# A change to a kernel

A Trainium2 kernel in raw Bass. Each change is traced through the code before it is run; then its result is given, and at the end why.

## The inputs

From the reference program:

~~~python
kernel_name = 'mk_xattn_ffn_d1_seqx_r4_0a30d2'
~~~

The reference program's inputs, by name, type and shape:

~~~text
x: float32 [128, 128, 256]
ctx_1024: float32 [128, 128, 256]
L0_xattn_wq: float32 [256, 256]
L0_xattn_wk: float32 [256, 256]
L0_xattn_wv: float32 [256, 256]
L0_xattn_wo: float32 [256, 256]
L0_ffn_W_in: float32 [256, 1024]
L0_ffn_b_in: float32 [1024]
L0_ffn_W_out: float32 [1024, 256]
L0_ffn_b_out: float32 [256]
~~~

## The kernel

This version passes the check below. Parts that the changes do not touch are left out, as marked.

~~~python
from contextlib import ExitStack
import concourse.bass as bass
from concourse import mybir
ALU = mybir.AluOpType
ACT = mybir.ActivationFunctionType
F32 = mybir.dt.float32
F16 = mybir.dt.float16
I16 = mybir.dt.int16
I32 = mybir.dt.int32
U32 = mybir.dt.uint32
AX_X = mybir.AxisListType.X
AX_XY = mybir.AxisListType.XY
RMAX = bass.bass_isa.ReduceOp.max
P = 128
HD = 16
# ... lines 16 to 24 stand in the diff
EPS = 1e-5
# ... lines 26 to 37 stand in the diff
    f = np.arange(NF)
    table = np.zeros((P, C_ALL), np.float64)
    angle = 2 * np.pi * np.outer(t, f) / P
    table[:, C_DFT:C_DFT + NF] = np.cos(angle)
    table[:, C_DFT + NF:C_DFT + P] = -np.sin(angle)
    table[:, C_DFT + NF] = np.cos(np.pi * t)
    cos = 2 * np.cos(angle.T) / P
# ... lines 45 to 64 stand in the diff
    FC = FF // P
    PAIRS = B // 2
    QUADS = B // 4
# ... lines 68 to 70 left out
    x1_v = x1_dram.rearrange("(n b) l d -> n l b d", b=2)
    x1_q = x1_dram.rearrange("(n b) l d -> n l b d", b=4)
    out_q = out.rearrange("(n b) l d -> n l b d", b=4)
    with ExitStack() as ctx:
        def sb(name, shape, dt):
            return ctx.enter_context(nc.sbuf_tensor(name, shape, dt))
        def sem(name):
            return ctx.enter_context(nc.semaphore(name))
        cst = sb("cst", [P, C_ALL], F32)
        dft = cst[:, C_DFT:C_DFT + P]
        ident = cst[:, C_ID:C_ID + P]
        mask = cst[:, C_MASK:C_MASK + P]
        low = cst[:, C_LOW:C_LOW + 1]
# ... lines 84 to 90 stand in the diff
        xq = xnt[:, :, :, :, :].bitcast(F16).rearrange("p n c b l -> p (n c b l)").rearrange(
            "p (q s c t) -> p q s c t", q=QUADS, s=2, c=DC)
        b_in_sb = sb("b_in_sb", [P, FC], F32)
        b_out_sb = sb("b_out_sb", [P, D], F32)
        xmax = sb("xmax", [P, PAIRS], F32)
# ... lines 96 to 99 left out
        wout_up = sb("wout_up", [P, FC], F32)
        wout_rel = sb("wout_rel", [P, FC], F32)
        z_scale = sb("z_scale", [P, FC], F32)
# ... lines 103 to 109 stand in the diff
            a = at[0]
            at[0] += n * words
            assert at[0] <= ARENA
# ... lines 113 to 133 stand in the diff
        ex = cut(2, 16, SMALL)
        head_dim = cut(1, 16, SMALL)[0]
        head_dim_i = head_dim.bitcast(I32)
        shift = cut(1, 16, SMALL)[0]
        ssum = cut(1, 4, ("p (g k) -> p g k", dict(g=4)))[0]
# ... lines 139 to 145 stand in the diff
        mv1 = cut(2, 4, PAIR)
        mv2 = cut(2, 4, PAIR)
        rs1 = cut(2, 2, ("p (b d) -> p b d", dict(b=2)))
        rs2 = cut(2, 2, ("p (b d) -> p b d", dict(b=2)))
# ... lines 150 to 161 stand in the diff
        hq = [v.bitcast(I16) for v in cut(2, 256, ("p (k) -> p k", {}))]
        gbuf = [v.bitcast(F16).rearrange("p (s f t) -> p s f t", s=2, f=FC)
                for v in cut(2, FC * 512, ("p (k) -> p k", {}))]
        yq = cut(1, 2048, ("p (m b d) -> p m b d", dict(m=2, b=4)))[0]
        bank = [ctx.enter_context(nc.psum_tensor(f"bank{n}", [P, 512], F32)) for n in range(8)]
        four = lambda n: bank[n][:, :].rearrange("p (c b l) -> p c b l", c=2, b=2)
        freq = lambda n: bank[n][:, :].rearrange("p (c r b f) -> p c r b f", c=2, r=2, b=2)
        pair = lambda n: bank[n][:, :].rearrange("p (b d) -> p b d", b=2)
        names = """const_in weights_in w_in_loaded ffn_in w_in_rounded w_in_back w_in_ready
# ... lines 171 to 185 stand in the diff
            if isinstance(n, int) and n <= 0:
                return
            eng.wait_ge(s, n)
        def upto(n):
            return min(n, PAIRS) if isinstance(n, int) else n
        s_passed = sem("s_passed")
        def wait_apart(eng, s, n):
# ... lines 193 to 210 stand in the diff
            sp.dma_start(w_in_raw, w_in.rearrange("(c p) d -> p c d", p=P)).then_inc(S["w_in_loaded"], 16)
            sp.dma_start(cst[:, :], table).then_inc(S["const_in"], 16)
            sp.dma_start(w_out_raw, w_out.rearrange("(c p) n -> p c n", p=P)).then_inc(S["ffn_in"], 16)
            def rows(v, p):
                if isinstance(p, int):
                    return v[p]
# ... lines 217 to 245 stand in the diff
                wait(sp, s_out[m], 16 * ((q - m) // 2) if isinstance(q, int) else (q - m) * 8)
                sp.dma_start(yq[:, m, :, :], rows(x1_q, q)).then_inc(s_x1_ld[m], 16)
            def store(q, m):
                wait(sp, S["c_out"], q + 1)
                sp.dma_start(rows(out_q, q), yq[:, m, :, :]).then_inc(s_out[m], 16)
# ... lines 251 to 258 left out
            for m in range(2):
                sp.wait_ge(s_out[m], 16 * (QUADS // 2))
        @block.tensor
        def _(pe):
            pe.wait_ge(S["const_in"], 16)
            pe.wait_ge(S["w_in_rounded"], 1)
            for f in range(FC):
# ... lines 266 to 275 stand in the diff
                wait(pe, S["cf_out"], p)
                for c in range(DC):
                    for b in range(2):
                        last = nc.tensor.matmul(freq(1)[:, c, :, b, :], cin[m][:, b, c * P:(c + 1) * P], dft, start=True, stop=True)
                last.then_inc(S["front_cf"], 1)
# ... lines 281 to 321 stand in the diff
                wait(pe, S["vt_out"], p + 1)
                wait(pe, S["xnt_out"], p - 1)
                for c in range(DC):
                    for b in range(2):
# ... lines 326 to 365 stand in the diff
            pe.wait_ge(S["xnt_out"], PAIRS)
            def hidden(q, f, b):
# ... lines 368 to 399 left out
            quad(QUADS, 0, False, True)
        @block.scalar
# ... lines 402 to 407 stand in the diff
            last.then_inc(S["w_in_ready"], 1)
            act.wait_ge(S["w_in_ready"], 2)
            def normalize(dst, src, rs, nm, done):
                for b in range(2):
# ... lines 412 to 465 stand in the diff
            steps(act, step)
            act.wait_ge(S["x_scale"], 1)
            def gelu(dst, b, f, done):
                nc.scalar.activation(dst, bank[b][:, :], ACT.Gelu, bias=b_in_sb[:, f:f + 1],
                                     scale=z_scale[:, f:f + 1]).then_inc(S[done], 1)
# ... lines 471 to 489 left out
        def _(pool):
            pool.wait_ge(S["wo_chain"], 1)
            nc.gpsimd.partition_all_reduce(wo_top, wo_part, P, RMAX).then_inc(S["wtop_all"], 1)
            pool.wait_ge(S["w_in_ready"], 2)
            nc.gpsimd.memset(half, -0.5).then_inc(S["half_ready"], 1)
            pool.wait_ge(S["half_ready"], 1)
            def rstd(p, m, mv, rs, nm, stats, chain, taken, done):
                pool.wait_ge(S[stats], p + 1)
                wait_apart(pool, S[stats], p + 1)
                if not isinstance(p, int) or p > 1:
                    wait_apart(pool, S[taken], p - 1)
                nc.gpsimd.tensor_scalar(nm[m], mv[m][:, :, 0:1], -1.0, None, ALU.mult)
                nc.gpsimd.tensor_scalar(rs[m], mv[m][:, :, 1:2], EPS, None, ALU.add).then_inc(S[chain], 1)
                pool.wait_ge(S[chain], p * 2 + 1)
                nc.gpsimd.tensor_tensor(rs[m], rs[m], half, ALU.pow).then_inc(S[chain], 1)
# ... lines 505 to 518 stand in the diff
            nc.gpsimd.partition_all_reduce(x_amax, xm_part, P, RMAX).then_inc(S["xmax_all"], 1)
            pool.wait_ge(S["hmax_part"], 1)
            nc.gpsimd.partition_all_reduce(h_amax, hm_part, P, RMAX).then_inc(S["hmax_all"], 1)
            def bias(q, m):
                wait(pool, s_x1_ld[m], 16 * ((q - m) // 2 + 1) if isinstance(q, int) else (q - m) * 8 + 16)
                nc.gpsimd.tensor_tensor(yq[:, m, :, :], yq[:, m, :, :], b_out_sb[:, :].unsqueeze(1).broadcast_to([P, 4, D]),
                                        ALU.add).then_inc(S["c_x1b"], 1)
# ... lines 526 to 529 left out
        def _(dve):
            V = nc.vector
            chain = [0]
            def link(ins):
                chain[0] += 1
                ins.then_inc(S["w_chain"], 1)
                dve.wait_ge(S["w_chain"], chain[0])
            def round_rows(raw, top_, up, ints):
# ... lines 538 to 540 left out
                link(V.tensor_scalar(up[:, :], up[:, :], INT8, None, ALU.mult))
                link(V.tensor_tensor(ints, raw, up[:, :].unsqueeze(2).broadcast_to([P, FC, D]), ALU.mult))
# ... lines 543 to 548 stand in the diff
            V.tensor_reduce(wo_part, wout_max[:, :], AX_X, ALU.max).then_inc(S["wo_chain"], 1)
            for f in range(FC // 2, FC):
                dve.wait_ge(S["w_in_back"], f + 1)
                last = V.tensor_copy(win16[:, :, f * P:(f + 1) * P], bank[f][:, 0:D].rearrange("p (c e) -> p c e", c=DC))
            last.then_inc(S["w_in_ready"], 1)
            dve.wait_ge(S["wtop_all"], 1)
            link(V.reciprocal(wo_topr, wo_top))
            link(V.tensor_scalar(wout_rel[:, :], wout_max[:, :], wo_topr, None, ALU.mult))
# ... lines 557 to 563 stand in the diff
                last.then_inc(S["ln_chain"], 1)
                wait_apart(dve, S["ln_chain"], t + 1)
                if not isinstance(t, int) or t > 1:
                    wait_apart(dve, S["rstd1"], t - 1)
                for b in range(2):
                    last = V.bn_aggr(mv1[m][:, b, :], st1[:, b, :])
                last.then_inc(S["ln1_stats"], 1)
            def select(p, n):
                m = n % 2
                dve.wait_ge(S["hd_done"], p + 1)
                V.tensor_tensor(hot, cst[:, C_IOTA:C_IOTA + HD].unsqueeze(1).unsqueeze(3).broadcast_to([P, 4, HD, KTOP]),
                                head_dim_i.unsqueeze(2).broadcast_to([P, 4, HD, KTOP]), ALU.is_equal).then_inc(S["w_chain"], 1)
                dve.wait_ge(S["exp_done"], p + 1)
                V.tensor_reduce(ssum[:, :, 0:1], ex[m], AX_X, ALU.add).then_inc(S["w_chain"], 1)
                dve.wait_ge(S["w_chain"], p * 5 + (base + 1))
                V.tensor_tensor(wsel, hot, ex[m].unsqueeze(2).broadcast_to([P, 4, HD, KTOP]), ALU.mult).then_inc(S["w_chain"], 1)
                dve.wait_ge(S["w_chain"], p * 5 + (base + 2))
# ... lines 581 to 599 stand in the diff
                V.tensor_tensor(prod[:, 1, :, :], qs[:, 1:3, :], ps, ALU.mult).then_inc(S["terms_done"], 1)
# ... lines 601 to 616 stand in the diff
                    wait_apart(dve, S["rstd2"], p - 1)
                for b in range(2):
                    last = V.bn_aggr(mv2[m][:, b, :], st2[:, b, :])
# ... lines 620 to 626 stand in the diff
                for g in range(4):
# ... lines 628 to 633 stand in the diff
                last.then_inc(S["top_done"], 1)
                dve.wait_ge(S["top_done"], p + 1)
                V.scalar_tensor_tensor(head_dim_i, lag[m][:, :, 0:KTOP], -1.0, low.unsqueeze(1).broadcast_to([P, 4, KTOP]),
                                       ALU.mult, ALU.add).then_inc(S["sc_top"], 1)
                dve.wait_ge(S["sc_top"], p * 2 + 2)
# ... lines 639 to 658 stand in the diff
                sc[0] += 1
                ins.then_inc(S["sc_chain"], 1)
                dve.wait_ge(S["sc_chain"], sc[0])
            dve.wait_ge(S["xmax_part"], PAIRS)
# ... lines 663 to 668 left out
            V.tensor_scalar(z_scale[:, :], z_scale[:, :], 1.0 / INT16, None, ALU.mult).then_inc(S["x_scale"], 1)
            def round_x(q):
                src = xnt[:, bass.ds(q * 2, 2), :, :, :].rearrange("p n c b l -> p c n (b l)")
                wait(dve, S["xlo_done"], q)
                V.tensor_scalar(xi, src, x_up, None, ALU.mult).then_inc(S["xi_done"], 1)
# ... lines 674 to 677 left out
                V.tensor_tensor(xq[:, bass.ds(q, 1), 1, :, :].rearrange("p q c t -> p (q c t)"),
                                xi.rearrange("p c n t -> p (c n t)"),
                                xq[:, bass.ds(q, 1), 0, :, :].rearrange("p q c t -> p (q c t)"),
                                ALU.subtract).then_inc(S["xlo_done"], 1)
            dve.wait_ge(S["xnt_out"], PAIRS)
            round_x(0)
            V.engine_nop().then_inc(S["b_max"], 4)
            def largest(q):
                for f in range(FC):
                    dve.wait_ge(S["b_gelu"], q * FC + (f + 1 + FC))
                    V.tensor_reduce(hmax[:, bass.ds(q, 1), f], hid[f % 4], AX_X, ALU.max, apply_absolute_value=True).then_inc(S["b_max"], 1)
# ... lines 689 to 693 left out
            V.tensor_reduce(hm_part, hmax[:, :, :], AX_XY, ALU.max).then_inc(S["hmax_part"], 1)
# ... lines 695 to 699 left out
            V.tensor_scalar(h_up, h_up, INT16, None, ALU.mult).then_inc(S["h_scale"], 1)
            dve.wait_ge(S["h_scale"], 1)
            def round_h(q, m):
                for f in range(FC):
                    dve.wait_ge(S["c_gelu"], q * FC + (f + 1))
                    V.tensor_scalar(hq[f % 2], hid[f % 4], h_up, None, ALU.mult).then_inc(S["c_hq"], 1)
# ... lines 706 to 708 left out
                    V.tensor_scalar(gbuf[m][:, 0, f, :], hq[f % 2], wout_rel[:, f:f + 1], None, ALU.mult).then_inc(S["c_hi"], 1)
                    dve.wait_ge(S["c_hi"], q * FC + (f + 1))
                    V.scalar_tensor_tensor(gbuf[m][:, 1, f, :], hq[f % 2], wout_rel[:, f:f + 1], gbuf[m][:, 0, f, :],
                                           ALU.mult, ALU.subtract).then_inc(S["c_lo"], 1)
            def finish(q, m):
                dve.wait_ge(S["c_x1b"], q + 1)
                for k in range(4):
# ... lines 716 to 723 stand in the diff
            with dve.Fori(1, QUADS // 2) as i:
                round_h(i * 2, 0)
# ... lines 726 to 731 left out
def kernel(**inputs):
# ... lines 733 to 737 left out
    arrays, args = {}, []
# ... lines 739 to 741 left out
    for name in _INS:
# ... lines 743 to 745 left out
        if name[-2:] in ("wq", "wk", "wv"):
            a = a.reshape(2 * P, NH, 2, HD).transpose(0, 2, 3, 1).reshape(a.shape)
# ... lines 748 to 756 stand in the diff
    xattn_ffn_kernel(nc, *args)
    return _run(nc, [arrays], core_ids=[0]).results[0]["out_0"]
~~~

## The check

Each version is built for the chip and then run in the instruction-level simulator with its race detector on. The run must end, and the outputs must be finite and agree with the reference within bounds. A version can fail by a data race, a semaphore race, a deadlock, NaN or inf, wrong values, a read of memory that it has not written, or a refusal by the build. The simulator fills memory that was never written with NaN and refuses most reads of bytes that still belong to an earlier tile. The race detector takes semaphore waits and drains, with what follows from them, as order. Queue order serves between TensorE's matmuls and transposes, except in the row-tile case below; on another engine it does not order a compute instruction's write after an earlier compute instruction's read, whatever the distance. It also counts as data races, when nothing orders them, two engines on one PSUM bank and 32-partition quadrant, reads included; two matmuls from different row tiles of one tiling mode into one bank and quadrant; and two Pool instructions in which different Q7 cores both read or both write the same 16 partitions, the cores being counted from each operand's start partition. A wait on an engine's compute instruction covers its earlier compute instructions. Most reads of SBUF or PSUM bytes last written under another tensor's name are refused, padding included.

## Change 1, to the kernel above

~~~diff
--- before.py
+++ after.py
@@ -16,9 +16,9 @@
 NH = P // HD
 NF = P // 2
 KTOP = 4
-UNROLL = 4
+UNROLL = 8
 PEELED = 8
-LAST = 4
+LAST = 5
 INT16 = 32767.0
 INT8 = 127.0
 TINY = 1e-8
@@ -26,12 +26,16 @@
 OUT_AFTER = (2, 4, 6, 7)
 C_DFT = 0
 C_INV = C_DFT + P
-C_ID = C_INV + 2 * 2 * P
+C_ID = C_INV
 C_MASK = C_ID + P
 C_IOTA = C_MASK + P
 C_LOW = C_IOTA + HD
 C_KEEP = C_LOW + 1
 C_ALL = C_KEEP + 3
+W_UP = 64.0
+Q_DOWN = 2.0 ** -16
+G_UP = P / 2.0
+CORR_UP = W_UP * W_UP * Q_DOWN * G_UP
 def constants():
     import numpy as np
     t = np.arange(P)
@@ -45,20 +49,23 @@
     sin = 2 * np.sin(angle.T) / P
     cos[0] = 1.0 / P
     sin[0] = -np.cos(np.pi * t) / P
+    inverse = np.zeros((P, 2, 2 * P))
     for n, m in enumerate((cos, -sin)):
-        at = C_INV + n * 2 * P
         for b in range(2):
-            table[b * NF:(b + 1) * NF, at + b * P:at + (b + 1) * P] = m
+            inverse[b * NF:(b + 1) * NF, n, b * P:(b + 1) * P] = m * G_UP
+    inv16 = np.zeros((P, 2, 2, 2 * P), np.float16)
+    inv16[:, 0] = inverse
+    inv16[:, 1] = inverse - inv16[:, 0]
     table[:, C_ID:C_ID + P] = np.eye(P)
     table[:, C_MASK:C_MASK + P] = (t[:, None] % NH) == (t[None, :] % NH)
     table[:, C_IOTA:C_IOTA + HD] = np.arange(HD)
     table[:, C_LOW] = t // NH + P
     keep = (t % NF != 0).astype(np.float64)
-    table[:, C_KEEP] = keep
-    table[:, C_KEEP + 1] = -keep
-    table[:, C_KEEP + 2] = 1 - keep
-    return table.astype(np.float32)
-def xattn_ffn_kernel(nc, x, ctx_in, ctx_turned, wq, wk, wv, wo, w_in, b_in, w_out, b_out, table, out, x1_dram):
+    table[:, C_KEEP] = keep * Q_DOWN
+    table[:, C_KEEP + 1] = -keep * Q_DOWN
+    table[:, C_KEEP + 2] = (1 - keep) * Q_DOWN
+    return table.astype(np.float32), inv16
+def xattn_ffn_kernel(nc, x, ctx_in, ctx_turned, wq, wk, wv, wo, w_in, b_in, w_out, b_out, table, inv_table, out, x1_dram):
     B, L, D = x.shape
     FF = w_in.shape[0]
     DC = D // P
@@ -84,7 +91,9 @@
         keep = cst[:, C_KEEP:C_KEEP + 1]
         minus_keep = cst[:, C_KEEP + 1:C_KEEP + 2]
         drop = cst[:, C_KEEP + 2:C_KEEP + 3]
-        w_attn = sb("w_attn", [P, 4, DC, D], F32)
+        wk32 = sb("wk32", [P, DC, D], F32)
+        w16 = sb("w16", [P, 2, 3, DC, D], F16)
+        inv16 = sb("inv16", [P, 2, 2, 2 * P], F16)
         win16 = sb("win16", [P, DC, FF], F16)
         wout16 = sb("wout16", [P, FC, D], F16)
         xnt = sb("xnt", [P, PAIRS, DC, 2, P], F32)
@@ -103,7 +112,7 @@
         one = sb("one", [P, 12], F32)
         x_amax, x_up, h_amax, h_up, y_scale, wo_top, wo_topr, wo_part, xm_part, hm_part = [
             one[:, n:n + 1] for n in range(10)]
-        ARENA = 14336
+        ARENA = 14700
         arena = sb("arena", [P, ARENA], F32)
         at = [0]
         def cut(n, words, shape):
@@ -113,21 +122,24 @@
             return [arena[:, a + k * words:a + (k + 1) * words].rearrange(shape[0], **shape[1]) for k in range(n)]
         PAIR = ("p (b d) -> p b d", dict(b=2))
         FOUR = ("p (c b l) -> p c b l", dict(c=2, b=2))
-        xin = cut(4, 512, PAIR)
+        xin = cut(UNROLL, 512, PAIR)
         cin = cut(2, 512, PAIR)
-        cturn = cut(2, 512, ("p (c k) -> p c k", dict(c=2)))
-        xn = cut(2, 512, PAIR)
-        x1 = cut(2, 512, PAIR)
-        xn1 = cut(2, 512, PAIR)
+        cturn = cut(1, 512, ("p (c k) -> p c k", dict(c=2)))[0]
+        xn = cut(1, 512, PAIR)[0]
+        x1 = cut(1, 512, PAIR)[0]
+        xn1 = cut(1, 512, PAIR)[0]
         FREQ = ("p (c r k) -> p c r k", dict(c=2, r=2))
         cf = cut(1, 512, FREQ)[0]
-        fx = cut(1, 512, FREQ)[0]
+        HALVES = ("p (s k) -> p s k", dict(s=2))
+        fx16 = cut(1, 512, HALVES)[0].bitcast(F16).rearrange("p s (c r k) -> p s c r k", c=2, r=2)
         qs = cut(1, 768, ("p (r e) -> p r e", dict(r=3)))[0]
         prod = cut(1, 1024, ("p (k r e) -> p k r e", dict(k=2, r=2)))[0]
-        csum = cut(1, 512, ("p (k e) -> p k e", dict(k=2)))[0]
+        csum = prod[:, :, 0, :]
+        cs16 = cut(1, 512, HALVES)[0].bitcast(F16).rearrange("p s (k e) -> p s k e", k=2)
+        ct16 = cut(1, 512, HALVES)[0].bitcast(F16).rearrange("p s (c k) -> p s c k", c=2)
         vt = cut(2, 512, FOUR)
         mt = cut(1, 512, FOUR)[0]
-        ot = cut(1, 512, FOUR)[0]
+        ot16 = cut(1, 512, HALVES)[0].bitcast(F16).rearrange("p s (c b l) -> p s c b l", c=2, b=2)
         SMALL = ("p (g k) -> p g k", dict(g=4))
         top = cut(2, 32, SMALL)
         lag = [v.bitcast(U32) for v in cut(2, 32, SMALL)]
@@ -139,7 +151,7 @@
         rsum = cut(1, 4, ("p (g k) -> p g k", dict(g=4)))[0]
         hot = cut(1, 256, ("p (g r k) -> p g r k", dict(g=4, r=HD)))[0]
         wsel = cut(1, 256, ("p (g r k) -> p g r k", dict(g=4, r=HD)))[0]
-        w16 = cut(1, 64, ("p (g r) -> p g r", dict(g=4)))[0]
+        wmix = cut(1, 64, ("p (g r) -> p g r", dict(g=4)))[0]
         wrep = cut(1, 512, ("p (g r h) -> p g r h", dict(g=4, r=HD)))[0]
         st1 = cut(1, 12, PAIR)[0]
         st2 = cut(1, 12, PAIR)[0]
@@ -150,12 +162,13 @@
         nm1 = cut(2, 2, ("p (b d) -> p b d", dict(b=2)))
         nm2 = cut(2, 2, ("p (b d) -> p b d", dict(b=2)))
         half = cut(1, 2, ("p (b d) -> p b d", dict(b=2)))[0]
-        RAW = 8 * 512
-        w_in_raw = arena[:, RAW:RAW + FC * D].rearrange("p (c d) -> p c d", c=FC)
-        w_out_raw = arena[:, RAW + 2048:RAW + 4096].rearrange("p (c n) -> p c n", c=FC)
-        w_in_i = arena[:, RAW + 4096:RAW + 5120].bitcast(I16).rearrange("p (c d) -> p c d", c=FC)
-        w_out_i = arena[:, RAW + 5120:RAW + 6144].bitcast(I16).rearrange("p (c d) -> p c d", c=FC)
-        w_in_qt = arena[:, RAW + 6144:RAW + 8192].rearrange("p (c d) -> p c d", c=FC)
+        raw = xnt[:, :, :, :, :].rearrange("p n c b l -> p (n c b l)")[:, PAIRS * 512 - 9728:PAIRS * 512]
+        w_in_raw = raw[:, 0:2048].rearrange("p (c d) -> p c d", c=FC)
+        w_out_raw = raw[:, 2048:4096].rearrange("p (c n) -> p c n", c=FC)
+        w_in_i = raw[:, 4096:5120].bitcast(I16).rearrange("p (c d) -> p c d", c=FC)
+        w_out_i = raw[:, 5120:6144].bitcast(I16).rearrange("p (c d) -> p c d", c=FC)
+        w_in_qt = raw[:, 6144:8192].rearrange("p (c d) -> p c d", c=FC)
+        w_attn_raw = raw[:, 8192:9728].rearrange("p (w c n) -> p w c n", w=3, c=DC)
         at = [0]
         xi = cut(1, 512, ("p (k) -> p k", {}))[0].bitcast(I16).rearrange("p (c n t) -> p c n t", c=2, n=2)
         hid = cut(4, 512, ("p (k) -> p k", {}))
@@ -171,15 +184,15 @@
             half_ready p1 p2 rstd1 rstd2 ln1 ln1_stats ln2_stats front_cf front_fx
             cf_out fx_out v_done k_done q_done vt_out q_out q_patched terms_done sums_done inv_done
             sc_top hd_done top_done shift_done exp_done w16_done wrep_done mt_done mt_out ot_done
-            ot_out y_done x1_done xn1_done xnt_done xnt_out xmax_part x_chain w_chain ln_chain
+            ot_out ot_low fx_low sum_high cs_ready ct_high ct_ready w_high w_split y_done x1_done xn1_done xnt_done xnt_out xmax_part x_chain w_chain ln_chain
             wo_chain sc_chain xmax_all xmax_done x_scale wtop_all xi_done xhi_done xlo_done b_mm
             b_gelu b_max hmax_part hmax_all h_scale c_mm c_gelu c_hq c_hi c_lo c_y c_x1b
             c_out""".split()
         S = {n: sem("s_" + n) for n in names}
-        s_x_in = [sem(f"s_x_in{n}") for n in range(4)]
-        s_t_in = [sem(f"s_t_in{n}") for n in range(2)]
+        s_x_in = [sem(f"s_x_in{n}") for n in range(UNROLL)]
+        s_t_in = sem("s_t_in")
         s_c_in = [sem(f"s_c_in{n}") for n in range(2)]
-        s_x1_st = [sem(f"s_x1_st{n}") for n in range(2)]
+        s_x1_st = sem("s_x1_st")
         s_x1_ld = [sem(f"s_x1_ld{n}") for n in range(2)]
         s_out = [sem(f"s_out{n}") for n in range(2)]
         def wait(eng, s, n):
@@ -193,18 +206,20 @@
             eng.wait_ge(s, n)
             if not isinstance(n, int):
                 eng.sem_inc(s_passed, 1)
-        def steps(eng, step):
+        def steps(eng, step, last=LAST):
             for t in range(PEELED):
                 step(t, t % UNROLL)
             with eng.Fori(PEELED // UNROLL, PAIRS // UNROLL) as j:
                 for k in range(UNROLL):
                     step(j * UNROLL + k, k)
-            for t in range(PAIRS, PAIRS + LAST):
+            for t in range(PAIRS, PAIRS + last):
                 step(t, t % UNROLL)
         def active(t, lagged):
             if isinstance(t, int):
                 return 0 <= t - lagged < PAIRS
             return True
+        def landed(t, n):
+            return 16 * (t // 2 + 1) if isinstance(t, int) else (t - n % 2) * 8 + 16
         block = ctx.enter_context(nc.Block())
         @block.sync
         def _(sp):
@@ -217,29 +232,38 @@
                 names = "abcde"[:len(v.shape) - 1]
                 return v[(bass.ds(p, 1),) + (slice(None),) * (len(v.shape) - 1)].rearrange(
                     f"n {' '.join(names)} -> (n {names[0]}) {' '.join(names[1:])}")
-            def load(t, n):
-                wait(sp, S["x1_done"], t - 3)
+            def load_x(t, n):
+                wait(sp, S["x1_done"], t - (UNROLL - 1))
                 sp.dma_start(xin[n], rows(x_v, t)).then_inc(s_x_in[n], 16)
+            def load_context(t, n):
                 wait(sp, S["front_cf"], t - 1)
                 sp.dma_start(cin[n % 2], rows(c_v, t)).then_inc(s_c_in[n % 2], 16)
-                wait(sp, S["v_done"], t - 1)
-                sp.dma_start(cturn[n % 2], rows(ctx_turned, t)).then_inc(s_t_in[n % 2], 16)
-            load(0, 0)
-            for n, w in enumerate((wq, wk, wv, wo)):
-                sp.dma_start(w_attn[:, n, :, :], w.rearrange("(c p) n -> p c n", p=P)).then_inc(S["weights_in"], 16)
-            load(1, 1)
+            def load_turned(p):
+                wait(sp, S["ct_ready"], p)
+                sp.dma_start(cturn, rows(ctx_turned, p)).then_inc(s_t_in, 16)
+            load_x(0, 0)
+            load_context(0, 0)
+            sp.dma_start(wk32[:, :, :], wk.rearrange("(c p) n -> p c n", p=P)).then_inc(S["weights_in"], 16)
+            for n, w in enumerate((wq, wv, wo)):
+                sp.dma_start(w_attn_raw[:, n, :, :], w.rearrange("(c p) n -> p c n", p=P)).then_inc(S["weights_in"], 16)
+            sp.dma_start(inv16[:, :, :, :], inv_table).then_inc(S["weights_in"], 16)
+            load_x(1, 1)
+            load_context(1, 1)
             sp.dma_start(b_in_sb[:, :], b_in.rearrange("(c p) -> p c", p=P), allow_slow_non_contiguous=True).then_inc(S["ffn_in"], 16)
             sp.dma_start(b_out_sb[:, :], b_out.rearrange("(a n) -> a n", a=1).broadcast_to([P, D])).then_inc(S["ffn_in"], 16)
             def step(t, n):
                 if active(t, 0) and not (isinstance(t, int) and t < 2):
-                    load(t, n)
-                if active(t, 4):
-                    p, m = t - 4, n % 2
+                    load_x(t, n)
+                if active(t, 1) and not (isinstance(t, int) and t < 3):
+                    load_context(t - 1, n - 1)
+                if active(t, 2):
+                    load_turned(t - 2)
+                if active(t, LAST + 1):
+                    p = t - (LAST + 1)
                     wait(sp, S["x1_done"], p + 1)
-                    sp.dma_start(rows(x1_v, p), x1[m]).then_inc(s_x1_st[m], 16)
-            steps(sp, step)
-            for m in range(2):
-                sp.wait_ge(s_x1_st[m], 16 * (PAIRS // 2))
+                    sp.dma_start(rows(x1_v, p), x1).then_inc(s_x1_st, 16)
+            steps(sp, step, LAST + 1)
+            sp.wait_ge(s_x1_st, 16 * PAIRS)
             sp.wait_ge(S["rstd2"], PAIRS)
             sp.wait_ge(S["xnt_out"], PAIRS)
             def load_x1(q, m):
@@ -266,10 +290,10 @@
                 for c in range(DC):
                     last = nc.tensor.transpose(bank[f][:, c * P:(c + 1) * P], w_in_qt[:, f, c * P:(c + 1) * P], ident)
                 last.then_inc(S["w_in_back"], 1)
-            pe.wait_ge(S["weights_in"], 64)
+            pe.wait_ge(S["weights_in"], 80)
+            pe.wait_ge(S["w_split"], 1)
             pe.wait_ge(S["w_in_ready"], 2)
-            def landed(t, n):
-                return 16 * (t // 2 + 1) if isinstance(t, int) else (t - n % 2) * 8 + 16
+            PARTS = ((0, 0), (1, 0), (0, 1))
             def dft_context(p, n):
                 m = n % 2
                 wait(pe, s_c_in[m], landed(p, n))
@@ -281,41 +305,50 @@
             def dft_norm(p, n):
                 m = n % 2
                 wait(pe, S["ln1"], p + 1)
-                wait(pe, S["mt_out"], p - 1)
+                wait(pe, S["fx_low"], p)
                 for c in range(DC):
                     for b in range(2):
-                        last = nc.tensor.matmul(freq(2)[:, c, :, b, :], xn[m][:, b, c * P:(c + 1) * P], dft, start=True, stop=True)
+                        last = nc.tensor.matmul(freq(2)[:, c, :, b, :], xn[:, b, c * P:(c + 1) * P], dft, start=True, stop=True)
                 last.then_inc(S["front_fx"], 1)
-            def project(p, b_, src, ready, w, taken, done):
-                wait(pe, S[ready], p + 1)
-                wait(pe, S[taken], p)
+            def project_k(p):
+                wait(pe, S["cf_out"], p + 1)
+                wait(pe, S["terms_done"], p)
                 for r in range(2):
                     for c in range(DC):
-                        last = nc.tensor.matmul(bank[b_][:, r * D:(r + 1) * D], src[:, c, r, :],
-                                                w_attn[:, w, c, :], start=c == 0, stop=c == DC - 1)
-                last.then_inc(S[done], 1)
+                        last = nc.tensor.matmul(bank[3][:, r * D:(r + 1) * D], cf[:, c, r, :], wk32[:, c, :],
+                                                start=c == 0, stop=c == DC - 1)
+                last.then_inc(S["k_done"], 1)
+            def project_q(p):
+                wait(pe, S["fx_low"], p + 1)
+                wait(pe, S["q_patched"], p)
+                for r in range(2):
+                    for c in range(DC):
+                        for n, (i, j) in enumerate(PARTS):
+                            last = nc.tensor.matmul(bank[4][:, r * D:(r + 1) * D], fx16[:, i, c, r, :], w16[:, j, 0, c, :],
+                                                    start=c == 0 and n == 0, stop=c == DC - 1 and n == 2)
+                last.then_inc(S["q_done"], 1)
             def project_v(p, n):
-                m = n % 2
-                wait(pe, s_t_in[m], landed(p, n))
+                wait(pe, S["ct_ready"], p + 1)
                 wait(pe, S["vt_out"], p)
                 for e in range(DC):
                     for c in range(DC):
-                        last = nc.tensor.matmul(bank[6][:, e * D:(e + 1) * D], w_attn[:, 2, c, e * P:(e + 1) * P],
-                                                cturn[m][:, c, :], start=c == 0, stop=c == DC - 1)
+                        for k, (i, j) in enumerate(PARTS):
+                            last = nc.tensor.matmul(bank[6][:, e * D:(e + 1) * D], w16[:, j, 1, c, e * P:(e + 1) * P],
+                                                    ct16[:, i, c, :], start=c == 0 and k == 0, stop=c == DC - 1 and k == 2)
                 last.then_inc(S["v_done"], 1)
             def mixing(p):
                 wait(pe, S["wrep_done"], p + 1)
-                wait(pe, S["fx_out"], upto(p + 2))
+                wait(pe, S["x1_done"], p)
                 for c in range(DC):
                     for b in range(2):
-                        last = nc.tensor.transpose(four(2)[:, c, b, :], wrep[:, 2 * c + b, :, :].rearrange("p r h -> p (r h)"), ident)
+                        last = nc.tensor.transpose(four(0)[:, c, b, :], wrep[:, 2 * c + b, :, :].rearrange("p r h -> p (r h)"), ident)
                 last.then_inc(S["mt_done"], 1)
             def turn_ln2(p, n):
                 wait(pe, S["xn1_done"], p + 1)
-                wait(pe, S["ot_out"], upto(p + 2))
+                wait(pe, S["ot_low"], upto(p + 2))
                 for c in range(DC):
                     for b in range(2):
-                        last = nc.tensor.transpose(four(7)[:, c, b, :], xn1[n % 2][:, b, c * P:(c + 1) * P], ident)
+                        last = nc.tensor.transpose(four(7)[:, c, b, :], xn1[:, b, c * P:(c + 1) * P], ident)
                 last.then_inc(S["xnt_done"], 1)
             def attend(p, n):
                 wait(pe, S["mt_out"], p + 1)
@@ -326,40 +359,43 @@
                         last = nc.tensor.matmul(four(7)[:, c, b, :], vt[n % 2][:, c, b, :], mt[:, c, b, :], start=True, stop=True)
                 last.then_inc(S["ot_done"], 1)
             def project_out(p):
-                wait(pe, S["ot_out"], p + 1)
-                wait(pe, S["x1_done"], p)
+                wait(pe, S["ot_low"], p + 1)
+                wait(pe, S["mt_out"], p + 1)
                 for b in range(2):
                     for c in range(DC):
-                        last = nc.tensor.matmul(pair(0)[:, b, :], ot[:, c, b, :], w_attn[:, 3, c, :], start=c == 0, stop=c == DC - 1)
+                        for n, (i, j) in enumerate(PARTS):
+                            last = nc.tensor.matmul(pair(0)[:, b, :], ot16[:, i, c, b, :], w16[:, j, 2, c, :],
+                                                    start=c == 0 and n == 0, stop=c == DC - 1 and n == 2)
                 last.then_inc(S["y_done"], 1)
             def inverse(p):
-                wait(pe, S["sums_done"], p + 1)
+                wait(pe, S["cs_ready"], p + 1)
                 wait(pe, S["top_done"], p)
                 for e in range(DC):
                     for k in range(2):
-                        last = nc.tensor.matmul(bank[5][:, e * D:(e + 1) * D], csum[:, k, e * P:(e + 1) * P],
-                                                cst[:, C_INV + k * D:C_INV + (k + 1) * D], start=k == 0, stop=k == 1)
+                        for n, (i, j) in enumerate(PARTS):
+                            last = nc.tensor.matmul(bank[5][:, e * D:(e + 1) * D], cs16[:, i, k, e * P:(e + 1) * P],
+                                                    inv16[:, j, k, :], start=k == 0 and n == 0, stop=k == 1 and n == 2)
                 last.then_inc(S["inv_done"], 1)
             def step(t, n):
                 if active(t, 1):
                     dft_context(t - 1, n - 1)
+                    dft_norm(t - 1, n - 1)
+                if active(t, 4):
+                    mixing(t - 4)
                 if active(t, 3):
-                    mixing(t - 3)
+                    project_v(t - 3, n - 3)
+                if active(t, 1):
+                    project_q(t - 1)
+                if active(t, 4):
+                    attend(t - 4, n - 4)
                 if active(t, 2):
                     inverse(t - 2)
                 if active(t, 1):
-                    dft_norm(t - 1, n - 1)
-                if active(t, 3):
-                    attend(t - 3, n - 3)
-                if active(t, 1):
-                    project(t - 1, 4, fx, "fx_out", 0, "q_patched", "q_done")
-                    project(t - 1, 3, cf, "cf_out", 1, "terms_done", "k_done")
-                if active(t, 3):
-                    project_out(t - 3)
-                if active(t, 1):
-                    project_v(t - 1, n - 1)
+                    project_k(t - 1)
                 if active(t, 4):
-                    turn_ln2(t - 4, n)
+                    project_out(t - 4)
+                if active(t, 5):
+                    turn_ln2(t - 5, n - 5)
             steps(pe, step)
             pe.wait_ge(S["top_done"], PAIRS)
             pe.wait_ge(S["x1_done"], PAIRS)
@@ -402,6 +438,8 @@
         def _(act):
             def copy(dst, src, done):
                 nc.scalar.activation(dst, src, ACT.Copy).then_inc(S[done], 1)
+            act.wait_ge(S["weights_in"], 64)
+            nc.scalar.activation(w16[:, 0], w_attn_raw, ACT.Copy, scale=W_UP).then_inc(S["w_high"], 1)
             for f in range(FC // 2):
                 act.wait_ge(S["w_in_back"], f + 1)
                 last = nc.scalar.activation(win16[:, :, f * P:(f + 1) * P], bank[f][:, 0:D].rearrange("p (c e) -> p c e", c=DC), ACT.Copy)
@@ -412,54 +450,63 @@
                     last = nc.scalar.activation(dst[:, b, :], src[:, b, :], ACT.Identity, bias=nm[:, b, :], scale=rs[:, b, :])
                 last.then_inc(S[done], 1)
             def step(t, n):
+                if active(t, 3):
+                    p, m = t - 3, (n - 3) % 2
+                    act.wait_ge(S["shift_done"], p + 1)
+                    wait(act, S["w16_done"], p - 1)
+                    nc.scalar.activation(ex[m], shift, ACT.Exp, scale=1.0 / CORR_UP).then_inc(S["exp_done"], 1)
                 if active(t, 1):
                     p = t - 1
                     act.wait_ge(S["front_cf"], p + 1)
                     wait(act, S["k_done"], p)
                     copy(cf.rearrange("p c r k -> p (c r k)"), bank[1][:, :], "cf_out")
-                if active(t, 4):
-                    p, m = t - 4, n % 2
-                    act.wait_ge(S["rstd2"], p + 1)
-                    wait(act, S["xmax_part"], p - 1)
-                    wait(act, S["xnt_done"], p - 1)
-                    normalize(xn1[m], x1[m], rs2[m], nm2[m], "xn1_done")
-                if active(t, 1):
-                    p = t - 1
                     act.wait_ge(S["front_fx"], p + 1)
                     wait(act, S["q_done"], p)
-                    copy(fx.rearrange("p c r k -> p (c r k)"), bank[2][:, :], "fx_out")
+                    copy(fx16[:, 0].rearrange("p c r k -> p (c r k)"), bank[2][:, :], "fx_out")
+                if active(t, 2):
+                    p = t - 2
+                    act.wait_ge(S["sums_done"], p + 1)
+                    wait(act, S["inv_done"], p)
+                    copy(cs16[:, 0], csum, "sum_high")
                 if active(t, 3):
-                    p = t - 3
-                    act.wait_ge(S["ot_done"], p + 1)
-                    wait(act, S["y_done"], p)
-                    copy(ot.rearrange("p c b l -> p (c b l)"), bank[7][:, :], "ot_out")
-                if active(t, 2):
-                    p, m = t - 2, n % 2
-                    act.wait_ge(S["shift_done"], p + 1)
-                    nc.scalar.activation(ex[m], shift, ACT.Exp).then_inc(S["exp_done"], 1)
+                    p, m = t - 3, (n - 3) % 2
+                    act.wait_ge(S["v_done"], p + 1)
+                    wait(act, S["ot_done"], p - 1)
+                    nc.scalar.activation(vt[m].rearrange("p c b l -> p (c b l)"), bank[6][:, :], ACT.Copy, scale=1.0 / W_UP).then_inc(S["vt_out"], 1)
                 if active(t, 1):
                     p = t - 1
                     act.wait_ge(S["q_done"], p + 1)
                     wait(act, S["terms_done"], p)
-                    nc.scalar.activation(qs[:, 0, :], bank[4][:, 0:D], ACT.Copy)
+                    nc.scalar.activation(qs[:, 0, :], bank[4][:, 0:D], ACT.Copy, scale=Q_DOWN)
                     nc.scalar.activation(qs[:, 1, :], bank[4][:, D:2 * D], ACT.Copy, scale=keep)
                     nc.scalar.activation(qs[:, 2, :], bank[4][:, 0:D], ACT.Copy, scale=minus_keep).then_inc(S["q_out"], 1)
+                if active(t, 4):
+                    p = t - 4
+                    act.wait_ge(S["ot_done"], p + 1)
+                    wait(act, S["y_done"], p)
+                    copy(ot16[:, 0].rearrange("p c b l -> p (c b l)"), bank[7][:, :], "ot_out")
+                if active(t, 2):
+                    p, m = t - 2, n % 2
+                    wait(act, s_t_in, p * 16 + 16)
+                    wait(act, S["v_done"], p)
+                    copy(ct16[:, 0], cturn, "ct_high")
+                if active(t, 5):
+                    p, m = t - 5, (n - 5) % 2
+                    act.wait_ge(S["rstd2"], p + 1)
+                    wait(act, S["xmax_part"], p)
+                    wait(act, S["xnt_done"], p)
+                    normalize(xn1, x1, rs2[m], nm2[m], "xn1_done")
+                if active(t, 3):
+                    p = t - 3
+                    act.wait_ge(S["w16_done"], p + 1)
+                    wait(act, S["mt_done"], p)
+                    copy(wrep, wmix.unsqueeze(3).broadcast_to([P, 4, HD, NH]), "wrep_done")
                 if active(t, 0):
                     act.wait_ge(S["rstd1"], t + 1)
-                    wait(act, S["front_fx"], t - 1)
-                    normalize(xn[n % 2], xin[n], rs1[n % 2], nm1[n % 2], "ln1")
-                if active(t, 2):
-                    p = t - 2
-                    act.wait_ge(S["w16_done"], p + 1)
-                    wait(act, S["mt_done"], p)
-                    copy(wrep, w16.unsqueeze(3).broadcast_to([P, 4, HD, NH]), "wrep_done")
-                if active(t, 1):
-                    p, m = t - 1, (n - 1) % 2
-                    act.wait_ge(S["v_done"], p + 1)
-                    wait(act, S["ot_done"], p - 1)
-                    copy(vt[m].rearrange("p c b l -> p (c b l)"), bank[6][:, :], "vt_out")
-                if active(t, 4):
-                    p = t - 4
+                    wait(act, S["front_fx"], t)
+                    normalize(xn, xin[n], rs1[n % 2], nm1[n % 2], "ln1")
+                if active(t, 5):
+                    p = t - 5
                     act.wait_ge(S["xnt_done"], p + 1)
                     dst = xnt[:, p, :, :, :] if isinstance(p, int) else xnt[:, bass.ds(p, 1), :, :, :].rearrange("p n c b l -> p (n c) b l")
                     copy(dst, four(7), "xnt_out")
@@ -505,14 +552,22 @@
                 pool.wait_ge(S[chain], p * 2 + 2)
                 nc.gpsimd.tensor_tensor(nm[m], nm[m], rs[m], ALU.mult).then_inc(S[done], 1)
             def step(t, n):
-                if active(t, 4):
-                    rstd(t - 4, n % 2, mv2, rs2, nm2, "ln2_stats", "p2", "xn1_done", "rstd2")
+                if active(t, 5):
+                    rstd(t - 5, (n - 5) % 2, mv2, rs2, nm2, "ln2_stats", "p2", "xn1_done", "rstd2")
+                if active(t, 2):
+                    p = t - 2
+                    pool.wait_ge(S["sum_high"], p + 1)
+                    nc.gpsimd.tensor_tensor(cs16[:, 1], csum, cs16[:, 0], ALU.subtract).then_inc(S["cs_ready"], 1)
                 if active(t, 0):
                     rstd(t, n % 2, mv1, rs1, nm1, "ln1_stats", "p1", "ln1", "rstd1")
+                if active(t, 2):
+                    p, m = t - 2, n % 2
+                    pool.wait_ge(S["ct_high"], p + 1)
+                    nc.gpsimd.tensor_tensor(ct16[:, 1], cturn, ct16[:, 0], ALU.subtract).then_inc(S["ct_ready"], 1)
                 if active(t, 1):
                     p = t - 1
                     pool.wait_ge(S["terms_done"], p + 1)
-                    wait(pool, S["inv_done"], p)
+                    wait(pool, S["cs_ready"], p)
                     nc.gpsimd.tensor_tensor(csum, prod[:, :, 0, :], prod[:, :, 1, :], ALU.add).then_inc(S["sums_done"], 1)
             steps(pool, step)
             pool.wait_ge(S["sc_chain"], 1)
@@ -543,6 +598,9 @@
             dve.wait_ge(S["w_in_loaded"], 16)
             round_rows(w_in_raw, win_max, win_up, w_in_i)
             V.tensor_copy(w_in_qt, w_in_i).then_inc(S["w_in_rounded"], 1)
+            dve.wait_ge(S["w_high"], 1)
+            flat = lambda v: v.rearrange("p w c n -> p (w c n)")
+            V.scalar_tensor_tensor(flat(w16[:, 1]), flat(w_attn_raw), W_UP, flat(w16[:, 0]), ALU.mult, ALU.subtract).then_inc(S["w_split"], 1)
             dve.wait_ge(S["ffn_in"], 48)
             round_rows(w_out_raw, wout_max, wout_up, w_out_i)
             V.tensor_copy(wout16[:, :, :], w_out_i)
@@ -557,7 +615,7 @@
             dve.wait_ge(S["w_in_ready"], 2)
             def norm1(t, n):
                 m = n % 2
-                wait(dve, s_x_in[n], 16 * (t // 4 + 1) if isinstance(t, int) else (t - n) * 4 + 16)
+                wait(dve, s_x_in[n], 16 * (t // UNROLL + 1) if isinstance(t, int) else (t - n) * (16 // UNROLL) + 16)
                 wait(dve, S["ln1_stats"], t)
                 for b in range(2):
                     last = V.bn_stats(st1[:, b, :], xin[n][:, b, :])
@@ -581,19 +639,22 @@
                 V.reciprocal(rsum[:, :, 0:1], ssum[:, :, 0:1]).then_inc(S["w_chain"], 1)
                 dve.wait_ge(S["w_chain"], p * 5 + (base + 3))
                 wait(dve, S["wrep_done"], p)
-                V.tensor_reduce(w16, wsel, AX_X, ALU.add).then_inc(S["w_chain"], 1)
+                V.tensor_reduce(wmix, wsel, AX_X, ALU.add).then_inc(S["w_chain"], 1)
                 dve.wait_ge(S["w_chain"], p * 5 + (base + 5))
-                V.tensor_tensor(w16, w16, rsum[:, :, 0:1].broadcast_to([P, 4, HD]), ALU.mult).then_inc(S["w16_done"], 1)
+                V.tensor_tensor(wmix, wmix, rsum[:, :, 0:1].broadcast_to([P, 4, HD]), ALU.mult).then_inc(S["w16_done"], 1)
             def mix_out(p):
                 dve.wait_ge(S["mt_done"], p + 1)
                 wait(dve, S["ot_done"], p)
-                V.tensor_tensor(mt.rearrange("p c b l -> p (c b) l"), four(2).rearrange("p c b l -> p (c b) l"),
+                V.tensor_tensor(mt.rearrange("p c b l -> p (c b) l"), four(0).rearrange("p c b l -> p (c b) l"),
                                 mask.unsqueeze(1).broadcast_to([P, 4, P]), ALU.mult).then_inc(S["mt_out"], 1)
+            def take_low(dst, src, high, ready, done, p):
+                dve.wait_ge(S[ready], p + 1)
+                V.tensor_tensor(dst, src, high, ALU.subtract).then_inc(S[done], 1)
             def products(p):
                 dve.wait_ge(S["q_out"], p + 1)
                 V.scalar_tensor_tensor(qs[:, 2, :], bank[4][:, D:2 * D], drop, qs[:, 2, :], ALU.mult, ALU.add).then_inc(S["q_patched"], 1)
                 dve.wait_ge(S["k_done"], p + 1)
-                wait(dve, S["sums_done"], p)
+                wait(dve, S["cs_ready"], p)
                 ps = bank[3][:, :].rearrange("p (r e) -> p r e", r=2)
                 V.tensor_tensor(prod[:, 0, :, :], qs[:, 0:2, :], ps, ALU.mult)
                 dve.wait_ge(S["q_patched"], p + 1)
@@ -601,16 +662,13 @@
             def residual(p, n):
                 m = n % 2
                 dve.wait_ge(S["y_done"], p + 1)
-                if isinstance(p, int):
-                    wait(dve, s_x1_st[m], 16 * ((p - m) // 2))
-                else:
-                    dve.wait_ge(s_x1_st[m], (p - m) * 8)
-                wait(dve, S["xn1_done"], p - 1)
-                V.tensor_tensor(x1[m], xin[n], pair(0), ALU.add).then_inc(S["x1_done"], 1)
+                wait(dve, s_x1_st, p * 16)
+                wait(dve, S["xn1_done"], p)
+                V.scalar_tensor_tensor(x1, pair(0), 1.0 / W_UP, xin[n], ALU.mult, ALU.add).then_inc(S["x1_done"], 1)
                 dve.wait_ge(S["x1_done"], p + 1)
                 wait(dve, S["ln2_stats"], p)
                 for b in range(2):
-                    last = V.bn_stats(st2[:, b, :], x1[m][:, b, :])
+                    last = V.bn_stats(st2[:, b, :], x1[:, b, :])
                 last.then_inc(S["x_chain"], 1)
                 wait_apart(dve, S["x_chain"], p + 1)
                 if not isinstance(p, int) or p > 1:
@@ -620,7 +678,7 @@
                 last.then_inc(S["ln2_stats"], 1)
             def magnitude(p, n):
                 wait_apart(dve, S["xn1_done"], p + 1)
-                V.tensor_reduce(xmax[:, bass.ds(p, 1)], xn1[n % 2], AX_XY, ALU.max, apply_absolute_value=True).then_inc(S["xmax_part"], 1)
+                V.tensor_reduce(xmax[:, bass.ds(p, 1)], xn1, AX_XY, ALU.max, apply_absolute_value=True).then_inc(S["xmax_part"], 1)
             def top_lags(p, n):
                 m = n % 2
                 wait_apart(dve, S["inv_done"], p + 1)
@@ -628,6 +686,7 @@
                     last = V.max(top[m][:, g, :], four(5)[:, g // 2, g % 2, :])
                 last.then_inc(S["sc_top"], 1)
                 dve.wait_ge(S["sc_top"], p * 2 + 1)
+                wait(dve, S["exp_done"], p)
                 V.tensor_tensor(shift, top[m][:, :, 0:KTOP], top[m][:, :, 0:1].broadcast_to([P, 4, KTOP]), ALU.subtract).then_inc(S["shift_done"], 1)
                 for g in range(4):
                     last = V.max_index(lag[m][:, g, :], top[m][:, g, :], four(5)[:, g // 2, g % 2, :])
@@ -639,20 +698,26 @@
                 V.tensor_scalar(head_dim_i, head_dim_i, HD - 1, None, ALU.bitwise_and).then_inc(S["hd_done"], 1)
             base = chain[0]
             def step(t, n):
+                if active(t, 5):
+                    residual(t - 5, (n - 5) % UNROLL)
+                if active(t, 1):
+                    take_low(fx16[:, 1].rearrange("p c r k -> p (c r k)"), bank[2][:, :],
+                        fx16[:, 0].rearrange("p c r k -> p (c r k)"), "fx_out", "fx_low", t - 1)
+                if active(t, 4):
+                    mix_out(t - 4)
                 if active(t, 3):
-                    mix_out(t - 3)
+                    select(t - 3, n - 3)
+                if active(t, 0):
+                    norm1(t, n)
+                if active(t, 4):
+                    take_low(ot16[:, 1].rearrange("p c b l -> p (c b l)"), bank[7][:, :],
+                        ot16[:, 0].rearrange("p c b l -> p (c b l)"), "ot_out", "ot_low", t - 4)
                 if active(t, 2):
                     top_lags(t - 2, n - 2)
-                if active(t, 0):
-                    norm1(t, n)
-                if active(t, 2):
-                    select(t - 2, n - 2)
-                if active(t, 4):
-                    magnitude(t - 4, n)
                 if active(t, 1):
                     products(t - 1)
-                if active(t, 3):
-                    residual(t - 3, (n - 3) % 4)
+                if active(t, 5):
+                    magnitude(t - 5, n - 5)
             steps(dve, step)
             sc = [0]
             def then(ins):
@@ -716,8 +781,7 @@
                     dve.wait_ge(S["c_y"], q * 4 + (k + 1))
                     last = V.scalar_tensor_tensor(yq[:, m, k, :], bank[4 + k][:, 0:D], y_scale, yq[:, m, k, :], ALU.mult, ALU.add)
                 last.then_inc(S["c_out"], 1)
-            for m in range(2):
-                dve.wait_ge(s_x1_st[m], 16 * (PAIRS // 2))
+            dve.wait_ge(s_x1_st, 16 * PAIRS)
             round_h(0, 0)
             round_h(1, 1)
             finish(0, 0)
@@ -748,9 +812,9 @@
         a = _np.ascontiguousarray(a)
         arrays[f"in_{name}"] = a
         args.append(nc.dram_tensor(f"in_{name}", a.shape, _mybir.dt.from_np(a.dtype), kind="ExternalInput").ap())
-    table = constants()
-    arrays["table"] = table
-    args.append(nc.dram_tensor("table", table.shape, _mybir.dt.float32, kind="ExternalInput").ap())
+    for name, table in zip(("table", "inverse_table"), constants()):
+        arrays[name] = table
+        args.append(nc.dram_tensor(name, table.shape, _mybir.dt.from_np(table.dtype), kind="ExternalInput").ap())
     shape = inputs["x"].shape
     args.append(nc.dram_tensor("out_0", shape, _mybir.dt.float32, kind="ExternalOutput").ap())
     args.append(nc.dram_tensor("x1_scratch", shape, _mybir.dt.float32, kind="Internal").ap())
~~~

### Trace

1. Hunks in order.
- Constants: `UNROLL` 8, `LAST` 5, `C_ID = C_INV`, new `W_UP`, `Q_DOWN`, `G_UP`, `CORR_UP`.
- Tables: the inverse becomes fp16 high and low parts times `G_UP`; the keep columns are times `Q_DOWN`.
- Tensors: `w_attn` becomes `wk32`, `w16`, `inv16`.
- Arena: `xin` has 8 slots; `xn`, `x1`, `xn1`, `cturn` have one; `csum` aliases `prod`; fp16 pairs `fx16`, `cs16`, `ct16`, `ot16` are new.
- Raw weights move into the tail of `xnt`.
- Semaphores: single `s_t_in` and `s_x1_st`; new low/high semaphores.
- SP: loads are split, and five DMAs count on `weights_in`.
- PE: three-term fp16 products, a new order, mixing in bank 0.
- ACT: the weight split on `weights_in` 64, a new order, scales.
- Pool and DVE: low parts, reordered steps, a scaled residual.
- Host: two tables.

2. Does the arena fit? Words: `xin` 4096, `cin` 1024, four singles 2048 (7168); `cf`, `fx16` 8192; `qs` 8960; `prod` 9984; `cs16`, `ct16` 11008; `vt` 12032; `mt`, `ot16` 13056; top and lag 13184; `ex`, `head_dim`, `shift` 13248; sums 13256; `hot`, `wsel` 13768; `wmix`, `wrep` 14344; statistics to 14402. That is under 14700. Fixed SBUF growth is about 1.5 KB: the arena gains 1456 B, while the smaller `cst` and attention weights replace old space nearly evenly. The total, which also needs PAIRS (`B // 2`), is not formed here.

3. Are the raw bytes in `xnt` written before being read, and free before reuse? They are views of the same tensor, filled by DMA. DVE finishes its reads before `norm1`, on whose chain every ACT `xnt_out` write depends, and ACT's own weight read is covered by `w_high`, which DVE waits for. This closes.

4. Do the dynamic counts agree? For j=1, k=3, t=11: `s_x_in[3]` waits (11-3)*2+16 = 32, the second load of slot 3. `load_x(11)` waits `x1_done` 4, so pair 3, the former user of the slot, is done. `load_context(t-1, n-1)` with n=0 gives slot 1 and an odd pair, matching `landed`. `residual(t-5, (n-5) % UNROLL)` picks the slot of t-5. The counts hold.

5. Can single buffers be overwritten early? `x1`: `wait(dve, s_x1_st, p * 16)` and `xn1_done` p cover the store and the ACT reader; the DVE statistics precede `rstd2`, hence `xn1_done`. `xn1`: `xmax_part` p and `xnt_done` p cover both readers. `xn`: `front_fx` t. `cturn`: `ct_ready` p follows both readers. `csum` in `prod`: products wait `cs_ready` p, after ACT's and Pool's reads. `shift`: the added `exp_done` p. All closed.

6. PSUM banks. Bank 2: ACT reads, then DVE after `fx_out`; `dft_norm` waits `fx_low` p. Bank 0: `mixing` waits `x1_done` p, `project_out` waits `mt_out` p+1. Bank 7: `attend` waits `xnt_out` p-1; in step t the last tenant is pair t-6, and p-1 = t-5 counts it; `turn_ln2` waits `ot_low` of p+2, capped by `upto`. Bank 4: `q_patched` p follows ACT's reads through `q_out`. No unordered pair shows.

7. Is there a cycle in a middle step t? PE `dft_norm` needs `fx_low` of the previous trip; `mixing(t-4)` needs `residual(t-5)`, first in DVE's step, whose `y_done` came a trip before. `project_q` needs DVE `fx_low`, second. `attend` needs `mix_out`, third. DVE `select(t-3)` needs ACT's exp, first in ACT's step. Pool's `cs_ready(t-2)` needs `sum_high`, whose `sums_done` came a trip before; `inverse`, then `top_lags`, follow. ACT's xn1 needs Pool `rstd2`, first in Pool's step. SP's store of pair t-6 in step t feeds residual(t-5), and SP's earlier waits there concern trips already done. SP uses one extra tail trip. No cycle.

8. Does ACT's wait cover its source? SP issues `wk32`, then the three `w_attn_raw` DMAs, then `sp.dma_start(inv16[:, :, :, :], inv_table).then_inc(S["weights_in"], 16)`. Nothing waits between them, so five DMAs are in flight on one semaphore, total 80. ACT says `act.wait_ge(S["weights_in"], 64)` and reads all of `w_attn_raw`. Any four completions, or a mix of partial engine counts, reach 64: for example wk, wq, wv and inv16 at 16 each, with wo at 0. The Trainium skill's DMA page states that completion is not FIFO per issuing engine, and that two DMAs in flight on one semaphore let a later one's engine increments fill the count of an earlier one. So 64 does not show that wo has landed.

9. Could another line order that read? ACT has no earlier wait; `w_in_back` comes after the activation. DVE's split waits only for `w_high`. PE's 80 guards PE alone. No order remains. The old code issued four DMAs and waited for the whole 64; the fifth DMA made 64 a partial count. The wait can be met by different increments, on every schedule of the issuing queue.

10. Are the scales consistent? `project_q` uses `w16`, which is 64 times wq; `qs` is times 2^-16; `project_k` uses `wk32`, loaded by plain DMA, with `cf` unscaled. The inverse carries 64. The correlation is thus scaled by 64 * 2^-16 * 64 = 2^-4. `CORR_UP` is 64*64*2^-16*64 = 4, and exp uses `scale=1.0 / CORR_UP`. The exponent comes out as 2^-4/4 = 1/64 of the true difference, where the older line was `ACT.Exp` without scale. The printed lines scale no wk. The softmax over the four lags would be flattened, so values may differ beyond the bounds; how far depends on the data.

11. Other scales: v is divided by `W_UP` at `vt`, y by `1.0 / W_UP` in `residual`. Those agree.

12. Weighing: the partial wait on `weights_in` stands in the start-up code, and a race report comes before any output is compared. The scale of 64 in the exponent is a second fault, seen only at the comparison, and would be the result if the detector took completions of one queue as ordered. The forecast is a semaphore race at ACT's wait for 64 of 80.

Verdict before the run: it fails with a semaphore race (chance of passing: 5 in 100).

### Result

The version failed with a semaphore race.

~~~text
SemaphoreRace: Activation (I-2649) waits for semaphore $101 s_weights_in >= 64, which can be met by SP (I-57) (incremented it to 16), SP (I-58) (incremented it to 32), SP (I-59) (incremented it to 48), SP (I-60) (incremented it to 64) and also by SP (I-58) (incremented it to 32), SP (I-59) (incremented it to 48), SP (I-60) (incremented it to 64), SP (I-61) (incremented it to 80): on hardware the wait may pass after either.
~~~

## Trying a fix

Steps 8 and 9 hold: Activation (I-2649) waits for `s_weights_in` >= 64, met by SP I-57 to I-60 or by I-58 to I-61, of 80 in all. The wait needs 80. The second fault, in step 10, is mended too, since `wk32` carries no `W_UP`.

~~~diff
--- before.py
+++ after.py
@@ -34,7 +34,7 @@
 C_ALL = C_KEEP + 3
 W_UP = 64.0
-Q_DOWN = 2.0 ** -16
+Q_DOWN = 2.0 ** -10
 G_UP = P / 2.0
-CORR_UP = W_UP * W_UP * Q_DOWN * G_UP
+CORR_UP = W_UP * Q_DOWN * G_UP
 def constants():
     import numpy as np
@@ -439,5 +439,5 @@
             def copy(dst, src, done):
                 nc.scalar.activation(dst, src, ACT.Copy).then_inc(S[done], 1)
-            act.wait_ge(S["weights_in"], 64)
+            act.wait_ge(S["weights_in"], 80)
             nc.scalar.activation(w16[:, 0], w_attn_raw, ACT.Copy, scale=W_UP).then_inc(S["w_high"], 1)
             for f in range(FC // 2):
~~~

At 80 every weight DMA has landed, and no SP wait stands before the fifth, so no cycle arises. With one `W_UP`, the correlation carries 64 * 2^-10 * 64 = 4, which equals `CORR_UP`. The spectral sums are at 1/16 of their true size, well placed for the fp16 pair. The remaining risks are a close choice of lags, the unformed space total, or a race in the reordered steps that the start-up fault hid. Chance of passing: 77 in 100.

The patched version passed the check.

The run confirms that a wait for the full total clears the race, and it shows no later fault in the simulator; the patched version was not run on a chip. The patch cures the fault. With one semaphore for all five loads, a wait for 80 orders ACT's split after `wk32` and `inv16` too, which it does not read. With those two on a semaphore of their own, ACT could wait for the full 48 of the three loads that it reads, and PE would wait for that semaphore and `w_split`. The scale hunks were not tested alone, and no run shows that `Q_DOWN` had to change.

## Why change 1 failed

The deciding rule, in the message, is that different increments can meet the wait. The Trainium skill's DMA page adds that completions are not FIFO per issuing engine, and that a later DMA's engine increments can fill an earlier one's count on a shared semaphore. Before the change, four weight loads and a wait for 64 made a full total.

A chip could be harmed too: by that page ACT could split weights whose load, for instance wo's, had not landed (not run).

The trace in hindsight. Step 8 decided it, and step 9 found no other order. The message's second set leaves out I-57, where the step's example left out wo; both are subsets of the same five.

Recounted: the arena ends at 14402 words, the trip at t=11 waits for 32, and `CORR_UP` was 4 against a true 2^-4. Step 3 closed too much: it took the raw bytes in `xnt` as written before they are read, and for `w_attn_raw` ACT's wait does not show that, as step 8 itself found.

Step 10's scale fault rests on the arithmetic. The patched version drops one `W_UP` and raises `Q_DOWN` to 2^-10, so that the correlation's factor and `CORR_UP` are both 4. The failing version's outputs were never compared, so no run shows how far they would have been off. The patched version's pass leaves the closings of steps 5 to 7 unrefuted in the simulator.

To carry over. When a change adds a DMA to a semaphore that several loads share, recount the total for every waiter. A wait below the full total does not say which loads have landed, unless the increments that it leaves out are ordered after the wait or after the increments that it counts.
